# A change to a kernel

A Trainium2 kernel in raw Bass. Each change is traced through the code before it is run; then its result is given, and at the end why.

## The inputs

From the reference program:

~~~python
kernel_name = 'mk_macaron_d2_jaxref_r8_0cad33'
~~~

The reference program's inputs, by name, type and shape:

~~~text
L0_attn_x: float32 [4, 256, 512]
L0_attn_wq: float32 [512, 512]
L0_attn_wk: float32 [512, 128]
L0_attn_wv: float32 [512, 128]
L0_attn_wo: float32 [512, 512]
L0_ffn_gate_w: float32 [8, 512]
L0_ffn_base_w: float32 [512, 512]
L0_ffn_base_b: float32 [512]
L0_ffn_lora_A: float32 [8, 16, 512]
L0_ffn_lora_B: float32 [8, 512, 16]
L1_attn_in_proj_w: float32 [18560, 512]
L1_attn_conv_w: float32 [10240, 1, 4]
L1_attn_conv_b: float32 [10240]
L1_attn_dt_bias: float32 [128]
L1_attn_D: float32 [128]
L1_attn_norm_w: float32 [8192]
L1_attn_out_proj_w: float32 [512, 8192]
L1_ffn_W_gate: float32 [1376, 512]
L1_ffn_W_up: float32 [1376, 512]
L1_ffn_W_down: float32 [512, 1376]
~~~

## The kernel

This version passes the check below. Parts that the changes do not touch are left out, as marked.

~~~python
from contextlib import ExitStack
import numpy as np
import concourse.bass as bass
from concourse import mybir
ALU = mybir.AluOpType
ACT = mybir.ActivationFunctionType
F32 = mybir.dt.float32
F32R = mybir.dt.float32r
BF16 = mybir.dt.bfloat16
AX = mybir.AxisListType
P = 128
B, S, D = 4, 256, 512
KC = D // P
NT = B * S // P
EPS = 1e-5
E, R = 8, 16
# ... lines 17 to 21 left out
NF = -(-F // P)
MH, MP, NG, NST = 128, 64, 8, 128
INTER = MH * MP
TPG = INTER // NG // P
GROUP = INTER // NG
SLOTA, SLOTB = 6, 4
# ... lines 28 to 35 left out
def build(nc, x_in, w0_in, b0_in, lb_in, wqkv_in, wo_in, fa_in, fb_in, ma_in, mb_in, dtw_in, chp_in, cst_in, out):
# ... lines 37 to 123 left out
    oacc = place("oacc", [P, NT, D], F32)
# ... lines 125 to 144 left out
    rstd = place("rstd", [P, NT], F32)
# ... lines 146 to 148 left out
    ps = ctx.enter_context(nc.psum_tensor("ps", [P, 8, 512], F32))
# ... lines 150 to 154 left out
    def sem(name):
        return ctx.enter_context(nc.semaphore(name))
    x_in_s = [sem(f"x_loaded{t}") for t in range(NT)]
    cst_in_s = sem("constants_loaded")
    chp_s = sem("params_loaded")
    w0_s = [sem(f"w0_loaded{kc}") for kc in range(KC)]
    lb_s, wq_s, wo_s, b0_s = (sem(n) for n in ("lb_loaded", "wqkv_loaded", "wo_loaded", "b0_loaded"))
    wres_hi, wres_lo = sem("resident_hi"), sem("resident_lo")
    w0_hi, w0_lo = sem("w0_hi"), sem("w0_lo")
    const_b = sem("bf16_constants")
    pads = sem("pads_cleared")
    x_new = sem("x_tile_updated")
    ln_var, ln_rstd, ln_norm, ln_tp, ln_hi, ln_lo = (
        sem(n) for n in ("ln_variance", "ln_rstd", "ln_normalized", "ln_transposed", "ln_hi", "ln_lo"))
    dve_step = sem("dve_step")
    act_step = sem("act_step")
    l0_bias, l0_mm, l0_max, l0_exp, l0_lw = (sem(n) for n in ("l0_bias", "l0_products", "l0_max", "l0_exp", "l0_lw"))
    l0_lwt, l0_lwhi, l0_lwlo, l0_lora = (sem(n) for n in ("l0_lw_transposed", "l0_lw_hi", "l0_lw_lo", "l0_lora"))
    a_proj, a_v, a_rope, a_qkt, a_qt, a_kt = (
        sem(n) for n in ("a_projected", "a_v_ready", "a_rope_ready", "a_qk_transposed", "a_qT_ready", "a_kT_ready"))
    a_qh, a_ql, a_kh, a_kl, a_pt2 = (
        sem(n) for n in ("a_q_hi", "a_q_lo", "a_k_hi", "a_k_lo", "a_probsT_second_ready"))
    a_s, a_nm, a_exp, a_rc, a_p, a_tr, a_pt, a_pv, a_ohi, a_olo, a_o = (
        sem(n) for n in ("a_scores", "a_negmax", "a_exp", "a_recip", "a_probs", "a_probs_transposed", "a_probsT_ready",
                         "a_pv", "a_out_hi", "a_out_lo", "a_out_projected"))
    rawA_s = [sem(f"rawA_loaded{i}") for i in range(SLOTA)]
    rawB_s = [sem(f"rawB_loaded{i}") for i in range(SLOTB)]
    A_hi, A_lo, B_hi, B_lo = (sem(n) for n in ("wA_hi", "wA_lo", "wB_hi", "wB_lo"))
    f_gu, f_g, f_h, f_hh, f_hl = (
        sem(n) for n in ("f_gate_up", "f_silu", "f_hidden", "f_hidden_hi", "f_hidden_lo"))
    m_dtp, m_dts, m_dtd, m_dtt, m_dA, m_cst, m_csf, m_end, m_u, m_wdt, m_erow, m_ctt, m_ctok, m_scr = (
        sem(n) for n in ("m_dt_product", "m_dt_act", "m_dt_ready", "m_dt_transposed", "m_dA", "m_cumsum", "m_cs_ready",
                         "m_to_chunk_end", "m_chunk_end_decay", "m_end_weights", "m_start_decay", "m_cs_transposed",
                         "m_cs_tokens", "m_scratch_written"))
    m_dttok = sem("m_dt_tokens")
    m_in, m_acc, m_tap, m_conv, m_gate = (
        sem(n) for n in ("m_in_product", "m_conv_start", "m_conv_taps", "m_conv_silu", "m_gate_silu"))
    m_cb, m_cbm, m_exp, m_s, m_tr, m_xdt = (
        sem(n) for n in ("m_cb_product", "m_cb_masked", "m_exp", "m_s", "m_x_transposed", "m_xdt"))
    m_rows = [sem(f"m_rows_loaded{i}") for i in range(2)]
    m_y, m_yx, m_yg, m_yhi, m_ylo, m_sq, m_ss, m_out, m_osum = (
        sem(n) for n in ("m_y", "m_y_skip", "m_y_gated", "m_y_hi", "m_y_lo", "m_sq", "m_sumsq", "m_out_product",
                         "m_out_summed"))
# ... lines 198 to 204 stand in the diff
    XB = [0, 0, 8, 16, 24, 24 + NT * NG]
    A0M = 2 * 2 * NF
    A0G = A0M + 1
    NA_G = 2 + 2 * TPG
    A0F = A0G + NG * NA_G
    B0G = 2 * NF
    B0F = B0G + NG * TPG
    GCH = 2 * NA_G
    XCH = 4 + 2 * TPG
    OB = 2 * NF
    DN = [0, OB + NT * NG * TPG // 2]
# ... lines 216 to 222 stand in the diff
    def ln_steps(i, k):
        steps = {1 + j: (k, AHEAD + j) for j in range(NT - AHEAD)}
        if i == 0:
            steps.update({NF + 2 + j: (k + 1, j) for j in range(AHEAD)})
        return steps
# ... lines 228 to 243 left out
    def _(sp):
# ... lines 245 to 256 left out
        def load_A(n, src, g=0, per=0):
            slot, m = n % SLOTA, n - SLOTA
# ... lines 259 to 264 left out
            sp.dma_start(rawA[:, slot, :], src).then_inc(rawA_s[slot], 16)
        def load_B(n, src, g=0, per=0):
            slot, m = n % SLOTB, n - SLOTB
# ... lines 268 to 273 left out
            sp.dma_start(rawB[:, slot, :], src).then_inc(rawB_s[slot], 16)
# ... lines 275 to 288 left out
        def mamba_rows(v, g):
            k = g * TPG + v
            if not (isinstance(k, int) and k < 2):
                sp.wait_ge(m_y, 2 * (k - 1) + FREE)
            h = slice(2 * k, 2 * k + 2) if isinstance(k, int) else bass.ds(2 * k, 2)
            sp.dma_start(eb[:, v % 2, :, :, :], scr[h].partition_broadcast(P)).then_inc(m_rows[v % 2], 16)
        def step(v, g, last=False):
            for i in step_tiles(v, last):
                mamba_A(i, g)
            if not (last and v == TPG - 1):
                mamba_rows(*next_step(v, g))
            if v % 2 == 0 and not (last and v == TPG - 2):
                mamba_B(v + 2, g)
                mamba_B(v + 3, g)
# ... lines 303 to 311 left out
        sp.dma_start(scr[:, NT:NT + B, :], erow[:, :, :]).then_inc(m_scr, 16)
# ... lines 313 to 323 left out
        for t in range(NT):
            sp.wait_ge(x_new, XB[5] + NT + t + 1)
# ... lines 326 to 328 left out
    def _(pool):
# ... lines 330 to 343 left out
        nc.gpsimd.tensor_scalar(bh[:, :], bh[:, :], 0.5, None, ALU.mult).then_inc(const_b, 1)
        pool.wait_ge(const_b, 1)
        def bias(i, k):
            for t in range(NT + AHEAD - 3):
                layer_rstd(*ln_tile(k, t + 3))
                if t < NT:
                    pool.wait_ge(ln_norm, 8 * k + t + 1)
                    nc.gpsimd.tensor_tensor(x[:, t, :], x[:, t, :], bh[:, :], ALU.add).then_inc(l0_bias, 1)
# ... lines 352 to 388 left out
        for n in range(16 * B):
# ... lines 390 to 398 left out
            nc.gpsimd.tensor_tensor(sl, sl, r, ALU.mult).then_inc(a_p, 1)
            if b + 1 < B and 3 <= s < 7:
                key_lo(b + 1, s - 3)
        def lo_A(n, g=0, per=0):
            pool.wait_ge(A_hi, g * per + n + 1)
            slot = n % SLOTA
            nc.gpsimd.tensor_tensor(wAl[:, slot, :], rawA[:, slot, :], wAh[:, slot, :].bitcast(F32),
                                    ALU.subtract).then_inc(A_lo, 1)
        def lo_B(n, g=0, per=0):
            pool.wait_ge(B_hi, g * per + n + 1)
            slot = n % SLOTB
# ... lines 410 to 414 left out
        def swiglu(i, k, a0, b0):
# ... lines 416 to 420 left out
            layer_rstd(k, AHEAD + 1)
# ... lines 422 to 435 left out
        for t in range(AHEAD, NT):
# ... lines 437 to 441 left out
        def square(v, g, p):
            pool.wait_ge(m_yg, 2 * (g * TPG + v) + p + 1 + FREE)
            half = slice(512 * p, 512 * p + 512)
            y = gt[:, v % 2, half]
            if v == 0:
                pool.wait_ge(m_ss, g + FREE)
                nc.gpsimd.tensor_tensor(sq[:, half], y, y, ALU.mult).then_inc(m_sq, 1)
            else:
                k = g * 2 * (TPG - 1) + 2 * (v - 1) + p + 1
                pool.wait_ge(m_sq, 2 * (g * TPG + v) + p + FREE)
                nc.gpsimd.tensor_tensor(sqt[:, :], y, y, ALU.mult).then_inc(m_sqt, 1)
                pool.wait_ge(m_sqt, k)
                nc.gpsimd.tensor_tensor(sq[:, half], sq[:, half], sqt[:, :], ALU.add).then_inc(m_sq, 1)
        def rstd_of(g):
# ... lines 456 to 465 stand in the diff
            if v % 2 == 1 and not (last and v == TPG - 1):
                lo_B(B0G + v + 1, g, TPG)
                lo_B(B0G + v + 2, g, TPG)
            if last and v == TPG - 1:
                for u in range(4):
                    lo_A(A0F + u)
                lo_B(B0F)
            if v == 0 and not first:
# ... lines 474 to 485 stand in the diff
        pool.sem_inc(m_rstd, FREE)
        step(0, 0, first=True)
        step(1, 0)
        with pool.Fori(0, NG - 1) as g:
# ... lines 490 to 496 stand in the diff
        rstd_of(NG - 1)
        swiglu(1, 5, A0F, B0F)
    @block.scalar
    def _(act):
        def layer_hi(k, t, bank):
            act.wait_ge(ln_tp, 8 * k + t + 1)
            nc.scalar.activation(xTh[:, :, t * P:(t + 1) * P], ps[:, bank, :].rearrange("p (k t) -> p k t", k=KC),
                                 ACT.Copy).then_inc(ln_hi, 1)
        for kc in range(KC):
            act.wait_ge(w0_s[kc], 16)
            nc.scalar.activation(w0h[:, kc, :], w0raw[:, kc, :], ACT.Copy).then_inc(w0_hi, 1)
# ... lines 508 to 510 left out
        nc.scalar.activation(lbh[:, :], lb_raw[:, :], ACT.Copy).then_inc(wres_hi, 1)
        act.wait_ge(cst_in_s, 16)
        nc.scalar.activation(identb[:, :], ident, ACT.Copy).then_inc(act_step, 1)
        for j in range(4):
            nc.scalar.activation(negb[:, j, :], cst[:, C_NEG:C_NEG + P], ACT.Copy).then_inc(act_step, 1)
        def hi_A(n, g=0, per=0):
            act.wait_ge(rawA_s[n % SLOTA], g * (16 * per // SLOTA) + after_slot_fill(n, SLOTA))
            nc.scalar.activation(wAh[:, n % SLOTA, :], rawA[:, n % SLOTA, :], ACT.Copy).then_inc(A_hi, 1)
        def hi_B(n, g=0, per=0):
            act.wait_ge(rawB_s[n % SLOTB], g * (16 * per // SLOTB) + after_slot_fill(n, SLOTB))
            nc.scalar.activation(wBh[:, n % SLOTB, :], rawB[:, n % SLOTB, :], ACT.Copy).then_inc(B_hi, 1)
        def experts(i, k):
            for t in range(-1, NT + AHEAD - 1):
                if t + 1 < NT + AHEAD and (k, t) != (0, -1):
                    layer_hi(*ln_tile(k, t + 1), 1)
                if 0 <= t - 1 < NT:
# ... lines 527 to 530 left out
                    nc.scalar.activation(lwTh[:, n % 2, :], ps[:, 0, 0:P], ACT.Copy).then_inc(l0_lwhi, 1)
                if 0 <= t < NT:
                    act.wait_ge(l0_max, 8 * i + t + 1)
                    nc.scalar.activation(e2[:, t % 2, :], v8[:, t % 2, 0:1], ACT.Exp, bias=v8[:, t % 2, 1:2],
                                         scale=-1.0).then_inc(l0_exp, 1)
                if i == 0 and t == 2:
                    act.wait_ge(wq_s, 16)
                    nc.scalar.activation(wqh[:, :, :], wqraw[:, :, :], ACT.Copy).then_inc(wres_hi, 1)
                if i == 0 and t == 4:
                    act.wait_ge(wo_s, 16)
                    nc.scalar.activation(woh[:, :, :], worh[:, :, :], ACT.Copy).then_inc(wres_hi, 1)
# ... lines 542 to 546 left out
        def key_hi(b, j):
# ... lines 548 to 552 left out
            nc.scalar.activation(kBD[b % 2][rows, 0, :, j, :], kT[rows, :, b * S:(b + 1) * S],
                                 ACT.Copy).then_inc(a_kh, 1)
        for t in range(NT + 1):
            if AHEAD <= t + 1 < NT:
                layer_hi(1, t + 1, 0)
            if 0 <= t < NT:
                act.wait_ge(a_proj, t + 1)
                act.wait_ge(pads, 1)
                nc.scalar.activation(vv[:, t, :, HD:2 * HD],
                                     ps[:, 3 + 2 * (t % 2), 256:384].rearrange("p (h d) -> p h d", d=HD),
                                     ACT.Copy).then_inc(a_v, 1)
            if 0 <= t - 1 < NT:
                act.wait_ge(a_qkt, t)
                for m in range(2):
                    nc.scalar.activation((xTh, xTl)[m][:, :, (t - 1) * P:t * P],
                                         ps[:, 6 + m, :].rearrange("p (k t) -> p k t", k=4),
                                         ACT.Copy).then_inc(a_qt, 1)
            if 0 <= t < NT:
# ... lines 571 to 573 left out
                nc.scalar.activation(qk[:, t % 2, 0:NH, 0:HD].bitcast(F32R), qs[:, t % 2, :, :],
                                     ACT.Copy).then_inc(a_qh, 1)
# ... lines 576 to 578 left out
        for n in range(N + LAG + 2):
            n3 = n - LAG
            if 0 <= n3 < 16 * B and n3 % 16 >= 8:
# ... lines 582 to 584 left out
                nc.scalar.activation(PT[:, 1, n3 % 4, :, :], ps[:, 7, :].rearrange("p (j q) -> p j q", j=4),
                                     ACT.Copy).then_inc(a_pt2, 1)
            if n >= LAG + 2 and (n - LAG - 2) % 4 == 3:
# ... lines 588 to 591 left out
                nc.scalar.activation(oTh[:, 2 * (u % 2):2 * (u % 2) + 2, :],
                                     ps[:, 1, 0:256].rearrange("p (k t) -> p k t", k=2),
                                     ACT.Copy).then_inc(a_ohi, 1)
            if n < 16 * B:
                b, s = n // 16, n % 16
                nk = 1 + s // 8
                bank = 2 + 2 * (n % 2)
# ... lines 599 to 611 left out
        def swiglu(i, k, a0, b0):
# ... lines 613 to 616 left out
            for s in range(2 * NF):
# ... lines 618 to 632 left out
                nc.scalar.activation(hh[:, n % 2, :], hs[:, n % 2, :], ACT.Copy).then_inc(f_hh, 1)
# ... lines 634 to 648 left out
        nc.scalar.activation(dts[:, 2, :], dts[:, 1, :], ACT.Exp, scale=-1.0).then_inc(m_dts, 1)
        act.wait_ge(m_dts, 3)
        nc.scalar.activation(dts[:, 1, :], dts[:, 2, :], ACT.Ln, bias=1.0).then_inc(m_dts, 1)
        def fetch_params(slot, g):
# ... lines 653 to 657 left out
            nc.scalar.activation(gpar[:, slot, 0:TPG * PX], px, ACT.Copy).then_inc(m_par, 1)
            nc.scalar.activation(gpar[:, slot, TPG * PX:], pbc, ACT.Copy).then_inc(m_par, 1)
        def fetch_starts(to, g, n):
            heads = slice(2 * TPG * g, 2 * TPG * g + n) if isinstance(g, int) else bass.ds(g * (2 * TPG), n)
            nc.scalar.activation(to[:, :, :], ctok[:, :, heads], ACT.Copy).then_inc(m_par, 1)
# ... lines 663 to 668 left out
        def conv_start(g, c, slot):
            n = conv_index(g, c)
            k = conv_index(0, c)
            act.wait_ge(m_in, g * GCH + c + 1)
            if not (isinstance(g, int) and g == 0 and k < 2):
                act.wait_ge(m_conv, n - 1)
            nc.scalar.activation(work[:, k % 2, :], ps[:, c % 3, :], ACT.Identity, bias=param(slot, c // 2, 4),
                                 scale=param(slot, c // 2, 3)).then_inc(m_acc, 1)
        def conv_silu(g, c):
            k = conv_index(0, c)
            tile, half = c // 2, slice(512 * (c % 2), 512 * (c % 2) + 512)
            act.wait_ge(m_tap, 3 * conv_index(g, c) + 3)
            if tile < 2:
                dst = (bT, cT)[tile][:, half]
                if not (isinstance(g, int) and g == 0):
                    act.wait_ge(m_cb, g * B)
            else:
                v = (tile - 2) // 2
                dst = xc[:, v % 2, half]
                if not (isinstance(g, int) and g * TPG + v < 2):
                    act.wait_ge(m_yg, 2 * (g * TPG + v - 1) + FREE)
            nc.scalar.activation(dst, work[:, k % 2, :], ACT.Silu).then_inc(m_conv, 1)
        def gate_silu(g, c):
            v = (c // 2 - 2) // 2
            act.wait_ge(m_in, g * GCH + c + 1)
            if not (isinstance(g, int) and g * TPG + v < 2):
                act.wait_ge(m_ylo, 2 * (g * TPG + v - 1) + FREE)
                act.wait_ge(m_sq, 2 * (g * TPG + v - 1) + FREE)
            nc.scalar.activation(gt[:, v % 2, 512 * (c % 2):512 * (c % 2) + 512], ps[:, c % 3, :],
                                 ACT.Silu).then_inc(m_gate, 1)
        def spans(v, g, p):
            k = g * TPG + v
            act.wait_ge(m_rows[v % 2], 16 * (g * (TPG // 2) + v // 2 + 1))
            for h in range(2):
                for t in range(4 * p, 4 * p + 4):
                    start = gc1[:, t, h:h + 1] if v == 0 else gc0[:, t, 2 * v + h:2 * v + h + 1]
                    last = nc.scalar.activation(eb[:, v % 2, h, t, :], eb[:, v % 2, h, t, :], ACT.Relu, bias=start,
                                                scale=-1.0)
            last.then_inc(m_neg, 1)
        def decay_exp(v, g, p):
            act.wait_ge(m_neg, 2 * (g * TPG + v) + p + 1)
            e = eb[:, v % 2, :, 4 * p:4 * p + 4, :].rearrange("p h t q -> p h (t q)")
            nc.scalar.activation(e, e, ACT.Exp, scale=-1.0).then_inc(m_exp, 1)
        def y_hi(g, v, p):
            k = g * TPG + v
            act.wait_ge(m_yg, 2 * k + p + 1 + FREE)
            act.wait_ge(m_out, g * (NT * TPG // 2) + OB + NT * (v // 2) - 4 + 4 * p)
# ... lines 716 to 726 stand in the diff
            gate = [c for c in todo if c not in conv]
            slot = 0
            tiles = step_tiles(v, last)
            if v == 0:
                act.wait_ge(m_yhi, 2 * g * TPG + FREE)
# ... lines 732 to 737 left out
            elif v == TPG - 1 and not last:
                slot = 1
# ... lines 740 to 742 left out
            if last and v == TPG - 1:
# ... lines 744 to 746 left out
                y_hi(g, v, 0)
                y_hi(g, v, 1)
                return
            vn = next_step(v, g)
            conv_start(gn, conv[0], slot)
            spans(*vn, 0)
# ... lines 753 to 772 stand in the diff
            gate_silu(gn, gate[1])
            decay_exp(*vn, 0)
            decay_exp(*vn, 1)
# ... lines 776 to 784 stand in the diff
        conv_start(0, 1, 1)
        for a in range(2):
            act.wait_ge(m_dtt, a + 1)
            nc.scalar.activation(dtt[:, 4 * a:4 * a + 4, :], ps[:, 6 + a, :].rearrange("p (t h) -> p t h", t=4),
                                 ACT.Copy).then_inc(m_dttok, 1)
        conv_silu(0, 0)
        conv_silu(0, 1)
        conv_start(0, 2, 1)
        conv_start(0, 3, 1)
        for a in range(2):
            act.wait_ge(m_cst, a + 1)
            nc.scalar.activation(csf[:, 4 * a:4 * a + 4, :], ps[:, 4 + a, :].rearrange("p (t l) -> p t l", t=4),
                                 ACT.Copy).then_inc(m_csf, 1)
# ... lines 798 to 800 left out
        nc.scalar.activation(wdt[:, :, :], ps[:, 3, :].rearrange("p (b h) -> p b h", b=B), ACT.Exp).then_inc(m_u, 1)
        for a in range(2):
            act.wait_ge(m_ctt, a + 1)
            nc.scalar.activation(ctok[:, 4 * a:4 * a + 4, :], ps[:, 6 + a, :].rearrange("p (t h) -> p t h", t=4),
                                 ACT.Copy).then_inc(m_ctok, 1)
# ... lines 806 to 809 left out
        spans(0, 0, 0)
        spans(0, 0, 1)
        decay_exp(0, 0, 0)
        decay_exp(0, 0, 1)
        conv_silu(0, 2)
        conv_silu(0, 3)
        hi_A(A0G + 5)
        conv_start(0, 4, 1)
        conv_start(0, 5, 1)
# ... lines 819 to 822 left out
        act.sem_inc(m_yhi, FREE)
        step(0, 0, first=True)
        step(1, 0, first=True)
# ... lines 826 to 834 left out
    def _(dve):
# ... lines 836 to 840 left out
        def layer_stats(k, t):
# ... lines 842 to 844 left out
            else:
                dve.wait_ge(x_new, XB[k] + t + 1)
            link(nc.vector.bn_stats(bst[:, s, :], x[:, t, :]))
            link(nc.vector.bn_aggr(bmv[:, s, :], bst[:, s, :]))
            nc.vector.tensor_scalar(brs[:, s:s + 1], bmv[:, s, 1:2], EPS, None, ALU.add).then_inc(ln_var, 1)
        def layer_norm(k, t):
# ... lines 851 to 854 left out
            nc.vector.tensor_scalar(work[:, s, :], x[:, t, :], bmv[:, s, 0:1], brs[:, s:s + 1],
                                    ALU.subtract, ALU.mult).then_inc(ln_norm, 1)
# ... lines 857 to 861 left out
        def layer(k, first, end, bank, update=None):
            for t in range(first, end + 2):
                if update and t < NT:
                    update(t)
                if t < NT:
                    layer_stats(k, t)
                if first <= t - 1 < NT:
                    layer_norm(k, t - 1)
                if t - 2 >= first:
                    layer_lo(k, t - 2, bank + t % 2)
        def experts(i, k):
            for t in range(-1, NT + AHEAD - 1):
# ... lines 874 to 892 left out
                if 0 <= t - 2 < NT:
# ... lines 894 to 898 left out
                    nc.vector.scalar_tensor_tensor(out=x[:, m, HALF0:D], in0=ps[:, 5 + m % 3, 0:D - HALF0], scalar=0.5,
                                                   in1=x[:, m, HALF0:D], op0=ALU.mult,
                                                   op1=ALU.add).then_inc(x_new, 1)
# ... lines 902 to 906 left out
                if 0 <= t < NT:
                    s, bank = t % 2, 5 + t % 3
# ... lines 909 to 924 left out
                    nc.vector.scalar_tensor_tensor(
# ... lines 926 to 928 left out
                        op0=ALU.mult, op1=ALU.mult).then_inc(l0_lw, 1)
        dve.wait_ge(cst_in_s, 16)
        experts(0, 0)
        def rope(t):
# ... lines 933 to 953 left out
            nc.vector.tensor_tensor(qk[:, t % 2, NH:NH + NKV, :].rearrange("p h (w d) -> p h w d", w=2),
                                    rk[:, 8:16, :].unsqueeze(2).to_broadcast([P, NKV, 2, HD]),
                                    rs[:, 32:40, :].unsqueeze(2).to_broadcast([P, NKV, 2, HD]),
                                    ALU.add).then_inc(a_rope, 1)
        def attention():
# ... lines 959 to 976 left out
            for n in range(N + LAG + 4):
                if n < N:
                    nk = 1 + n % 16 // 8
                    bank = 2 + 2 * (n % 2)
                    dve.wait_ge(a_s, n + 1)
                    link(nc.vector.tensor_reduce(
                        mx[:, n % 2, :], ps[:, bank:bank + nk, :].rearrange("p c (j k) -> p j c k", j=4),
# ... lines 984 to 986 left out
                    nc.vector.tensor_scalar(nm[:, n % 2, :], mx[:, n % 2, :], -HD ** -0.5, None,
                                            ALU.mult).then_inc(a_nm, 1)
# ... lines 989 to 1007 left out
                if n >= LAG + 4 and (n - LAG - 4) % 8 == 7:
                    t = (n - LAG - 4) // 8
                    dve.wait_ge(a_o, t + 1)
                    nc.vector.tensor_tensor(x[:, t, :], ps[:, 0, :], x[:, t, :], ALU.add).then_inc(x_new, 1)
        attention()
        experts(1, 2)
# ... lines 1014 to 1022 stand in the diff
                layer_stats(k, AHEAD + 1)
            for s in range(2 * NF):
                n = 2 * NF * i + s
                dve.wait_ge(f_g, n + 1)
                dve.wait_ge(f_gu, 2 * n + 2)
                if n >= 2:
                    dve.wait_ge(f_hl, n - 1)
                nc.vector.tensor_tensor(hs[:, n % 2, :], ps[:, 2 * (n % 2) + 1, :], gs[:, n % 2, :],
                                        ALU.mult).then_inc(f_h, 1)
# ... lines 1032 to 1043 left out
                    layer_stats(k + 1, 0)
                    layer_norm(k + 1, 0)
                    layer_stats(k + 1, 1)
                if s % NF == NF - 1:
                    dve.wait_ge(m_out, DN[i] + s + 1)
                    for q in range(4):
# ... lines 1050 to 1060 stand in the diff
        link(nc.vector.scalar_tensor_tensor(out=dts[:, 0, :], in0=dts[:, 0, :], scalar=0.0, in1=dts[:, 1, :],
                                            op0=ALU.max, op1=ALU.add))
        nc.vector.tensor_scalar(dts[:, 0, :], dts[:, 0, :], 0.001, 100.0, ALU.max, ALU.min).then_inc(m_dtd, 1)
        def param(g, tile, which):
            if tile < 2:
                at = CP_BC + tile * PBC + which
                per = 2 * PBC
            else:
                at = (tile - 2) // 2 * PX + which
                per = TPG * PX
            if isinstance(g, int):
                at = at + g * per
                return chp[:, at:at + 1]
            return chp[:, bass.ds(g * per + at, 1)]
# ... lines 1075 to 1085 stand in the diff
                    dve.wait_ge(m_tap, 3 * n + j - 1)
                nc.vector.scalar_tensor_tensor(out=acc[:, :, j:S], in0=src[:, :, 0:S - j],
# ... lines 1088 to 1094 stand in the diff
            nc.vector.tensor_copy(cbO[:, b, :], ps[:, bank, P:2 * P]).then_inc(m_cbm, 1)
        def scale_x(v, g, p):
            k = g * TPG + v
            dve.wait_ge(m_tr, 2 * k + p + 1)
            h = slice(2 * k, 2 * k + 2) if isinstance(g, int) else bass.ds(2 * k, 2)
            src = ps[:, TBANK[p], :].rearrange("p (t h d) -> p t h d", t=4, h=2)
            nc.vector.tensor_tensor(xdt[:, 4 * p:4 * p + 4, :].rearrange("p t (h d) -> p t h d", h=2), src,
                                    dtt[:, 4 * p:4 * p + 4, h].unsqueeze(3).to_broadcast([P, 4, 2, MP]), ALU.mult)
            nc.vector.tensor_tensor(xo[:, 2 * p:2 * p + 2, :].rearrange("p t (h d) -> p t h d", h=2), src[:, 0:4:2],
                                    wdt[:, 2 * p:2 * p + 2, h].unsqueeze(3).to_broadcast([P, 2, 2, MP]),
                                    ALU.mult).then_inc(m_xdt, 1)
        def decay_off(v, g, p):
            k = g * TPG + v
            dve.wait_ge(m_rows[v % 2], 16 * (g * (TPG // 2) + v // 2 + 1))
            if v == 0:
                dve.wait_ge(m_cbm, B * (g + 1))
            e = eb[:, v % 2, :, NT + 2 * p:NT + 2 * p + 2, :].rearrange("p h t q -> p h (t q)")
            w = cbO[:, 2 * p:2 * p + 2, :].rearrange("p t q -> p (t q)")
            nc.vector.tensor_tensor(e, e, w.unsqueeze(1).to_broadcast([P, 2, 2 * P]), ALU.mult)
        def decay(v, g, p):
# ... lines 1115 to 1117 left out
            nc.vector.tensor_tensor(e, e, w.unsqueeze(1).to_broadcast([P, 2, 4 * P]), ALU.mult).then_inc(m_s, 1)
        def skip(g, v, p):
            k = 2 * (g * TPG + v) + p
            half = slice(512 * p, 512 * p + 512)
            dve.wait_ge(m_y, k + 1 + FREE)
            nc.vector.scalar_tensor_tensor(out=xc[:, v % 2, half], in0=xc[:, v % 2, half],
                                           scalar=param(g, 2 + 2 * v, 5), in1=ps[:, YBANK[p], :], op0=ALU.mult,
                                           op1=ALU.add).then_inc(m_yx, 1)
        def gate(g, v, p):
            k = 2 * (g * TPG + v) + p
            half = slice(512 * p, 512 * p + 512)
            dve.wait_ge(m_yx, k + 1 + FREE)
            dve.wait_ge(m_gate, k + 1)
            nc.vector.tensor_tensor(gt[:, v % 2, half], xc[:, v % 2, half], gt[:, v % 2, half],
                                    ALU.mult).then_inc(m_yg, 1)
        def y_lo(g, v, p):
            half = slice(512 * p, 512 * p + 512)
            dve.wait_ge(m_yhi, 2 * (g * TPG + v) + p + 1 + FREE)
# ... lines 1136 to 1147 stand in the diff
                nc.vector.tensor_tensor(oacc[:, t, :], ps[:, OBANK[t % 3], :], oacc[:, t, :],
                                        ALU.add).then_inc(m_osum, 1)
        def mean_square(g, bank):
            dve.wait_ge(m_ss, g + 1 + FREE)
            nc.vector.tensor_scalar(ss[:, :], ps[:, bank, 0:NT], 1.0 / GROUP, EPS, ALU.mult,
                                    ALU.add).then_inc(m_var, 1)
        def step(v, g, last=False, first=False):
# ... lines 1155 to 1166 stand in the diff
            gate(g, v, 0)
            skip(g, v, 1)
            gate(g, v, 1)
            if len(conv) > 2:
                taps(gn, conv[2])
            y_lo(g, v, 0)
            if len(conv) > 2:
                taps(gn, conv[3])
            y_lo(g, v, 1)
            if len(conv) > 2:
                taps(gn, conv[4])
                taps(gn, conv[5])
                for b in range(B):
                    mask_cb(gn, b)
            if more:
                vn = next_step(v, g)
                decay_off(*vn, 0)
                decay_off(*vn, 1)
                scale_x(*vn, 0)
                scale_x(*vn, 1)
            if v % 2 == 1:
                for t in range(4 if more else NT):
                    evacuate(v, g, t)
            if more:
                decay(*vn, 0)
                decay(*vn, 1)
            else:
                mean_square(g, 5)
        taps(0, 0)
        taps(0, 1)
        dve.wait_ge(m_dttok, 2)
        nc.vector.tensor_tensor(dA[:, :, :], dtt[:, :, :],
                                cst[:, C_A:C_A + MH].unsqueeze(1).to_broadcast([P, NT, MH]),
                                ALU.mult).then_inc(m_dA, 1)
        dve.wait_ge(m_u, 1)
        nc.vector.tensor_tensor(wdt[:, :, :], wdt[:, :, :], dtt[:, 0:NT:2, :], ALU.mult).then_inc(m_wdt, 1)
        for c in range(2, 6):
            taps(0, c)
        for b in range(B):
            mask_cb(0, b)
        dve.sem_inc(m_yg, FREE)
        dve.sem_inc(m_ylo, FREE)
        dve.sem_inc(m_yx, FREE)
        dve.sem_inc(m_osum, FREE)
        decay_off(0, 0, 0)
        decay_off(0, 0, 1)
        dve.wait_ge(m_wdt, 1)
        scale_x(0, 0, 0)
        scale_x(0, 0, 1)
# ... lines 1216 to 1226 stand in the diff
    def _(pe):
        def mm(o, l, r, start, end, **kw):
            return nc.tensor.matmul(o, l, r, start=start, stop=end, **kw)
        def product(o, lh, ll, rh, rl, start=True, end=True, **kw):
            passes = [(a, b) for l, r in ((lh, rh), (lh, rl), (ll, rh)) for a, b in zip(l, r)]
            for n, (a, b) in enumerate(passes):
                last = mm(o, a, b, start and n == 0, end and n == len(passes) - 1, **kw)
            return last
        def layer_transpose(k, t, bank, single):
# ... lines 1236 to 1239 left out
            for kc in range(KC):
                last = nc.tensor.transpose(ps[:, bank, kc * P:(kc + 1) * P], work[:, t % 2, kc * P:(kc + 1) * P], ident)
# ... lines 1242 to 1245 left out
        def experts(i, k):
# ... lines 1247 to 1262 left out
            for t in range(-1, NT + AHEAD - 1):
                if t + 1 < NT + AHEAD:
                    layer_transpose(*ln_tile(k, t + 1), 1, True)
                if 0 <= t < NT:
# ... lines 1267 to 1269 left out
                    if t >= 3:
                        pe.wait_ge(x_new, XB[k] + 8 * (k > 0) + t - 2)
# ... lines 1272 to 1289 left out
        def attention():
            pe.wait_ge(wres_lo, 9)
            pe.wait_ge(act_step, 5)
            pe.wait_ge(x_new, XB[1] + NT)
            for t in range(NT + 1):
# ... lines 1295 to 1307 left out
                if t >= 1:
# ... lines 1309 to 1314 left out
                    for m in range(10):
                        bank, at = ((6 + m // 4), m % 4) if m < 8 else (1, m - 8)
# ... lines 1317 to 1324 left out
            for n in range(N + LAG + 3):
                if n < N:
                    b, s = n // 16, n % 16
                    qc, tt, r = s // 8, s // 4 % 2, s % 4
                    bank = 2 + 2 * (n % 2)
# ... lines 1330 to 1372 left out
                if n >= LAG + 3 and (n - LAG - 3) % 8 == 7:
                    t = (n - LAG - 3) // 8
                    pe.wait_ge(a_olo, 2 * t + 2)
                    if t >= 1:
                        pe.wait_ge(x_new, XB[2] + t)
# ... lines 1378 to 1386 left out
        def swiglu(i, k, a0, b0):
# ... lines 1388 to 1391 left out
            pe.wait_ge(x_new, XB[k] + NT)
            for s in range(2 * NF + 1):
                n = 2 * NF * i + s
                if s < 2 * NF:
                    half = s // NF
                    if s % NF == 0:
                        pe.wait_ge(ln_lo, 8 * k + 4 + 4 * half)
# ... lines 1399 to 1414 left out
                if s >= 1:
                    m = s - 1
                    nb = b0 + m
                    if m % NF == 0 and (m > 0):
                        pe.wait_ge(x_new, XB[k] + 8 + 4)
                    pe.wait_ge(f_hl, n)
                    pe.wait_ge(B_lo, nb + 1)
                    slot = (n - 1) % 2
                    for q in range(4):
                        cols = slice(q * P, (q + 1) * P)
                        last = product(ps[:, 4 + q, :], [hh[:, slot, cols]], [hl[:, slot, cols]],
# ... lines 1426 to 1429 left out
        def in_chunk(g, c):
            tile, half = c // 2, c % 2
            n = A0G + tile
            if half == 0:
                pe.wait_ge(A_lo, g * NA_G + n + 1)
            if not (isinstance(g, int) and g == 0 and c < 3):
# ... lines 1436 to 1443 left out
                    pe.wait_ge(m_gate, gp * 2 * TPG + (ptile - 3) // 2 * 2 + p % 2 + 1)
            wh, wl = wA(n)
            cols = slice(512 * half, 512 * half + 512)
            return product(ps[:, c % 3, :], wh, wl, [xTh[:, kc, cols] for kc in range(KC)],
                           [xTl[:, kc, cols] for kc in range(KC)])
# ... lines 1449 to 1461 stand in the diff
        def transposes(v, g, p):
# ... lines 1463 to 1473 stand in the diff
            last.then_inc(m_tr, 1)
        def y_products(v, g, p):
            k = g * TPG + v
            pe.wait_ge(m_s, 2 * k + p + 1)
            pe.wait_ge(m_xdt, 2 * k + p + 1)
            pe.wait_ge(m_yx, 2 * k + p - 1 + FREE)
            halves = [(h, slice(MP * h, MP * h + MP)) for h in range(2)]
            for q in range(2):
                b = 2 * p + q
                first, second = slice(q * S, q * S + P), slice(q * S + P, q * S + S)
                for h, rows in halves:
                    mm(ps[rows, YBANK[p], first], xdt[:, 2 * b, rows], eb[:, v % 2, h, 2 * b, :], True, True,
                       tile_position=(0, MP * h))
                for h, rows in halves:
                    mm(ps[rows, YBANK[p], second], xdt[:, 2 * b + 1, rows], eb[:, v % 2, h, 2 * b + 1, :], True, False,
                       tile_position=(0, MP * h))
                for h, rows in halves:
# ... lines 1491 to 1497 stand in the diff
                pe.wait_ge(B_lo, B0G + g * TPG + v + 1)
            pe.wait_ge(m_ylo, 2 * k + half + 1 + FREE)
# ... lines 1500 to 1509 stand in the diff
                last = product(ps[:, OBANK[t % 3], :], [yTh[:, q, cols] for q in range(2)],
                               [yTl[:, q, cols] for q in range(2)], [wBh[:, q, :] for q in nb],
                               [wBl[:, q, :] for q in nb])
                last.then_inc(m_out, 1)
        def sum_squares(g, bank):
            pe.wait_ge(m_sq, 2 * TPG * (g + 1) + FREE)
            pe.wait_ge(m_osum, 32 * g + 24 + 6 + FREE)
            for t in range(NT):
                last = mm(ps[:, bank, t:t + 1], sq[:, t * P:(t + 1) * P], ones, True, True)
            last.then_inc(m_ss, 1)
        def step(v, g, last=False, first=False):
            gn, todo = step_chunks(v, g, last)
            more = not (last and v == TPG - 1)
            if more:
                chunk(gn, todo[0])
                chunk(gn, todo[1])
            if v % 2 == 0 and not first:
                vp, gp = (v - 1, g) if v else (TPG - 1, g - 1)
                out_products(vp, gp, 1)
                if v == 0:
                    sum_squares(gp, 4)
            y_products(v, g, 0)
            y_products(v, g, 1)
            for c in todo[2:7]:
                chunk(gn, c)
            if v == TPG - 1 and more:
                bc(gn, 0)
                bc(gn, 1)
                chunk(gn, todo[7])
                bc(gn, 2)
                bc(gn, 3)
            if more:
                transposes(*next_step(v, g), 0)
                transposes(*next_step(v, g), 1)
            if v % 2 == 1:
                out_products(v, g, 0, not more)
            if not more:
                out_products(v, g, 1)
                sum_squares(g, 5)
        pe.wait_ge(A_lo, A0M + 1)
        pe.wait_ge(ln_lo, 8 * 4 + AHEAD)
        chunk(0, 0)
        pe.wait_ge(x_new, XB[4] + NT)
        wh, wl = wA(A0M)
        for half in range(2):
            if half:
                for t in range(AHEAD, NT):
                    layer_transpose(4, t, 3 + t % 2, False)
                pe.wait_ge(ln_lo, 40)
            cols = slice(512 * half, 512 * half + 512)
            last = product(ps[:, 6 + half, :], wh, wl, [xTh[:, kc, cols] for kc in range(KC)],
# ... lines 1561 to 1576 left out
        mm(ps[:, 3, :].rearrange("p (b h) -> p b h", b=B), low, dA[:, 0:NT:2, :], True, True).then_inc(m_end, 1)
        chunk(0, 4)
        for a in range(2):
            pe.wait_ge(m_csf, a + 1)
            pe.wait_ge(m_dttok, a + 1)
            for t in range(4):
                last = nc.tensor.transpose(ps[:, 6 + a, t * P:(t + 1) * P], csf[:, 4 * a + t, :], ident)
            last.then_inc(m_ctt, 1)
# ... lines 1585 to 1595 stand in the diff
        with pe.Fori(0, NG - 1) as g:
            for v in range(1, TPG):
                step(v, g)
            step(0, g + 1)
        for v in range(1, TPG):
            step(v, NG - 1, last=True)
# ... lines 1602 to 1624 left out
def kernel(**inputs):
# ... lines 1626 to 1659 left out
    conv = _np.concatenate([cw, cbias], 2)
# ... lines 1661 to 1679 left out
~~~

## The check

Each version is built for the chip and then run in the instruction-level simulator with its race detector on. The run must end, and the outputs must be finite and agree with the reference within bounds. A version can fail by a data race, a semaphore race, a deadlock, NaN or inf, wrong values, a read of memory that it has not written, or a refusal by the build. The simulator fills memory that was never written with NaN and refuses most reads of bytes that still belong to an earlier tile.

## Change 1, to the kernel above

~~~diff
--- before.py
+++ after.py
@@ -198,7 +198,6 @@
     m_sqt = sem("m_square")
     m_neg = sem("m_decay_exponent")
     m_rstd = sem("m_rstd")
-    m_scaled = sem("m_out_scaled")
     m_var = sem("m_mean_square")
     m_par = sem("m_params")
     out_s = sem("out_stored")
@@ -216,7 +215,8 @@
     FREE = 2
     OBANK = (7, 3, 4)
     YBANK = (5, 6)
-    TBANK = (3, 4)
+    TBANK = YBANK
+    CBANK = (3, 4)
     AHEAD = 4
     def ln_tile(k, t):
         return (k, t) if t < NT else (k + 1, t - NT)
@@ -456,10 +456,6 @@
             pool.wait_ge(m_var, g + 1 + FREE)
             nc.gpsimd.tensor_tensor(rstd[:, :], ss[:, :], cst[:, C_POW:C_POW + NT],
                                     ALU.pow).then_inc(m_rstd, 1)
-        def add_out(g, t):
-            pool.wait_ge(m_scaled, NT * g + t + 1)
-            pool.wait_ge(x_new, XB[4] + NT * (g + 1))
-            nc.gpsimd.tensor_tensor(x[:, t, :], x[:, t, :], oacc[:, t, :], ALU.add).then_inc(x_new, 1)
         def step(v, g, last=False, first=False):
             for i in step_tiles(v, last):
                 lo_A(A0G + i, g, NA_G)
@@ -474,12 +470,6 @@
                 rstd_of(g - 1)
             square(v, g, 0)
             square(v, g, 1)
-            if v == 0 and not first:
-                for t in range(4):
-                    add_out(g - 1, t)
-        def step1_adds(g):
-            for t in range(4, NT):
-                add_out(g, t)
         lo_A(A0G + 5)
         pool.sem_inc(m_sq, FREE)
         pool.sem_inc(m_var, FREE)
@@ -490,7 +480,6 @@
             for v in range(2, TPG):
                 step(v, g)
             step(0, g + 1)
-            step1_adds(g)
             step(1, g + 1)
         for v in range(2, TPG):
             step(v, NG - 1, last=True)
@@ -716,11 +705,6 @@
             half = slice(512 * p, 512 * p + 512)
             nc.scalar.activation(yTh[:, v % 2, half], gt[:, v % 2, half], ACT.Copy,
                                  scale=param(0, 2 + 2 * v, 6)).then_inc(m_yhi, 1)
-        def scale_out(g, t):
-            act.wait_ge(m_rstd, g + 1 + FREE)
-            act.wait_ge(m_osum, 32 * g + 24 + t + 1 + FREE)
-            nc.scalar.activation(oacc[:, t, :], oacc[:, t, :], ACT.Copy,
-                                 scale=rstd[:, t:t + 1]).then_inc(m_scaled, 1)
         def step(v, g, last=False, first=False):
             gn, todo = step_chunks(v, g, last)
             conv = [c for c in todo if c < 4 or (c // 2) % 2 == 0]
@@ -753,20 +737,25 @@
             conv_start(gn, conv[1], slot)
             for i in tiles[len(tiles) // 2:]:
                 hi_A(A0G + i, g, NA_G)
-            spans(*vn, 1)
-            if v == 1 and not first:
-                for t in range(4, NT):
-                    scale_out(g - 1, t)
-            conv_silu(gn, conv[0])
-            conv_silu(gn, conv[1])
-            y_hi(g, v, 0)
-            for c in range(2, len(conv), 2):
-                conv_start(gn, conv[c], slot)
-                conv_start(gn, conv[c + 1], slot)
-                if c == 2:
-                    y_hi(g, v, 1)
-                conv_silu(gn, conv[c])
-                conv_silu(gn, conv[c + 1])
+            if len(conv) > 2:
+                conv_silu(gn, conv[0])
+                conv_start(gn, conv[2], slot)
+                conv_silu(gn, conv[1])
+                conv_start(gn, conv[3], slot)
+                y_hi(g, v, 0)
+                y_hi(g, v, 1)
+                conv_silu(gn, conv[2])
+                conv_start(gn, conv[4], slot)
+                conv_silu(gn, conv[3])
+                conv_start(gn, conv[5], slot)
+                spans(*vn, 1)
+                conv_silu(gn, conv[4])
+                conv_silu(gn, conv[5])
+            else:
+                spans(*vn, 1)
+                conv_silu(gn, conv[0])
+                conv_silu(gn, conv[1])
+                y_hi(g, v, 0)
             gate_silu(gn, gate[0])
             if len(conv) == 2:
                 y_hi(g, v, 1)
@@ -776,9 +765,6 @@
             if v % 2 == 1:
                 hi_B(B0G + v + 1, g, TPG)
                 hi_B(B0G + v + 2, g, TPG)
-            if v == 0 and not first:
-                for t in range(4):
-                    scale_out(g - 1, t)
         fetch_params(1, 0)
         act.wait_ge(m_par, 2)
         conv_start(0, 0, 1)
@@ -1014,9 +1000,9 @@
         def swiglu(i, k):
             steps = ln_steps(i, k)
             if i == 1:
-                layer(k, 0, AHEAD, 0, last_update)
+                layer(k, 0, AHEAD, 0, lambda t: update(NG - 1, t))
                 for t in range(AHEAD + 2, NT):
-                    last_update(t)
+                    update(NG - 1, t)
             else:
                 layer_stats(k, AHEAD)
                 layer_norm(k, AHEAD)
@@ -1050,11 +1036,6 @@
                         t = 4 * (s // NF) + q
                         nc.vector.scalar_tensor_tensor(out=x[:, t, :], in0=ps[:, 4 + q, :], scalar=0.5, in1=x[:, t, :],
                                                        op0=ALU.mult, op1=ALU.add).then_inc(x_new, 1)
-        def last_update(t):
-            dve.wait_ge(m_rstd, NG + FREE)
-            dve.wait_ge(m_osum, 32 * NG - 8 + t + 1 + FREE)
-            nc.vector.scalar_tensor_tensor(out=x[:, t, :], in0=oacc[:, t, :], scalar=rstd[:, t:t + 1],
-                                           in1=x[:, t, :], op0=ALU.mult, op1=ALU.add).then_inc(x_new, 1)
         swiglu(0, 3)
         layer(4, AHEAD, NT, 3)
         dve.wait_ge(m_dts, 4)
@@ -1075,11 +1056,11 @@
         def conv_index(g, c):
             tile = c // 2
             return g * XCH + (c if tile < 2 else 4 + (tile - 2) // 2 * 2 + c % 2)
-        def taps(g, c):
+        def taps(g, c, which=(1, 2, 3)):
             n, k = conv_index(g, c), conv_index(0, c)
             acc = work[:, k % 2, :].rearrange("p (b l) -> p b l", b=2)
             src = ps[:, c % 3, :].rearrange("p (b l) -> p b l", b=2)
-            for j in range(1, 4):
+            for j in which:
                 if j == 1:
                     dve.wait_ge(m_acc, n + 1)
                 else:
@@ -1088,7 +1069,7 @@
                                                scalar=param(g, c // 2, 3 - j), in1=acc[:, :, j:S],
                                                op0=ALU.mult, op1=ALU.add).then_inc(m_tap, 1)
         def mask_cb(g, b):
-            bank = YBANK[b % 2]
+            bank = CBANK[b % 2]
             dve.wait_ge(m_cb, B * g + b + 1)
             same = ps[:, bank, :].rearrange("p (s q) -> p s q", s=2)[:, :, 0:P]
             nc.vector.tensor_tensor(cbD[:, 2 * b:2 * b + 2, :], same, tri.unsqueeze(1).to_broadcast([P, 2, P]), ALU.mult)
@@ -1136,12 +1117,20 @@
             nc.vector.scalar_tensor_tensor(out=yTl[:, v % 2, half], in0=gt[:, v % 2, half],
                                            scalar=param(g, 2 + 2 * v, 6), in1=yTh[:, v % 2, half].bitcast(F32),
                                            op0=ALU.mult, op1=ALU.subtract).then_inc(m_ylo, 1)
+        def update(g, t):
+            if t % 4 == 0:
+                dve.wait_ge(m_rstd, g + 1 + FREE)
+            dve.wait_ge(m_osum, 32 * g + 24 + t + 1 + FREE)
+            nc.vector.scalar_tensor_tensor(out=x[:, t, :], in0=oacc[:, t, :], scalar=rstd[:, t:t + 1],
+                                           in1=x[:, t, :], op0=ALU.mult, op1=ALU.add).then_inc(x_new, 1)
         def evacuate(v, g, t):
             j = v // 2
             done = 8 * j + t + 1
             dve.wait_ge(m_out, g * (NT * TPG // 2) + OB + done)
             if j == 0:
-                dve.wait_ge(x_new, g * NT + XB[4] + t + 1)
+                if not (isinstance(g, int) and g == 0):
+                    update(g - 1, t)
+                    dve.wait_ge(x_new, g * NT + XB[4] + t + 1)
                 nc.vector.tensor_copy(oacc[:, t, :], ps[:, OBANK[t % 3], :]).then_inc(m_osum, 1)
             else:
                 dve.wait_ge(m_osum, 32 * g + done - 8 + FREE)
@@ -1155,12 +1144,17 @@
             gn, todo = step_chunks(v, g, last)
             conv = [c for c in todo if c < 4 or (c // 2) % 2 == 0]
             more = not (last and v == TPG - 1)
+            drain = v % 2 == 0 and not first
+            before = (v - 1, g) if v else (TPG - 1, g - 1)
             if more:
                 taps(gn, conv[0])
-                taps(gn, conv[1])
-            if v % 2 == 0 and not first:
-                for t in range(4, NT):
-                    evacuate(*((v - 1, g) if v else (TPG - 1, g - 1)), t)
+                taps(gn, conv[1], (1,))
+                if drain:
+                    evacuate(*before, 4)
+                taps(gn, conv[1], (2, 3))
+            if drain:
+                for t in range(5, NT):
+                    evacuate(*before, t)
                 if v == 0:
                     mean_square(g - 1, 4)
             skip(g, v, 0)
@@ -1216,11 +1210,14 @@
         decay(0, 0, 0)
         decay(0, 0, 1)
         step(0, 0, first=True)
+        step(1, 0)
+        step(2, 0)
         with dve.Fori(0, NG - 1) as g:
-            for v in range(1, TPG):
+            for v in range(3, TPG):
                 step(v, g)
-            step(0, g + 1)
-        for v in range(1, TPG):
+            for v in range(3):
+                step(v, g + 1)
+        for v in range(3, TPG):
             step(v, NG - 1, last=True)
         swiglu(1, 5)
     @block.tensor
@@ -1449,13 +1446,13 @@
         def chunk(g, c):
             in_chunk(g, c).then_inc(m_in, 1)
         def bc(g, b):
-            bank = YBANK[b % 2]
+            bank = CBANK[b % 2]
             if b >= 2:
                 pe.wait_ge(m_cbm, B * g + b - 1)
             else:
                 pe.wait_ge(m_conv, XCH * g + 4)
                 if not (isinstance(g, int) and g == 0):
-                    pe.wait_ge(m_yx, g * (2 * TPG) - 1 + b + FREE)
+                    pe.wait_ge(m_osum, 32 * g - 8 + FREE)
             o = b * S
             mm(ps[:, bank, 0:256], bT[:, o:o + P], cT[:, o:o + S], True, True)
             mm(ps[:, bank, 256:384], bT[:, o + P:o + S], cT[:, o + P:o + S], True, True).then_inc(m_cb, 1)
@@ -1463,11 +1460,7 @@
             k = g * TPG + v
             pe.wait_ge(m_conv, g * XCH + 4 + 2 * v + p + 1)
             if not (isinstance(k, int) and k == 0):
-                pe.wait_ge(m_xdt, 2 * k + p - 1)
-                if v % 2 == 1:
-                    pe.wait_ge(m_osum, 32 * g + 8 * (v // 2) + FREE)
-                if v == 1:
-                    pe.wait_ge(m_var, g + FREE)
+                pe.wait_ge(m_yx, 2 * k + p - 1 + FREE)
             for t in range(4):
                 cols = slice((4 * p + t) * P, (4 * p + t + 1) * P)
                 last = nc.tensor.transpose(ps[:, TBANK[p], t * P:(t + 1) * P], xc[:, v % 2, cols], ident)
@@ -1491,7 +1484,7 @@
                     last = mm(ps[rows, YBANK[p], second], xo[:, b, rows], eb[:, v % 2, h, NT + b, :], False, True,
                               tile_position=(0, MP * h))
             last.then_inc(m_y, 1)
-        def out_products(v, g, half, edge=False):
+        def out_products(v, g, half, last=False):
             k, j = g * TPG + v, v // 2
             nb = [(B0G + v - 1) % SLOTB, (B0G + v) % SLOTB]
             if half == 0:
@@ -1500,10 +1493,12 @@
             for t in range(4 * half, 4 * half + 4):
                 if t == 0:
                     pe.wait_ge(m_osum, 32 * g + 8 * j - 1 + FREE)
-                elif t in (1, 2) and not edge:
-                    pe.wait_ge(m_xdt, 2 * (k + 1) + t)
                 elif t in (1, 2):
                     pe.wait_ge(m_osum, 32 * g + 8 * j + FREE)
+                    if v == 1 and t == 2:
+                        pe.wait_ge(m_var, g + FREE)
+                    if v == TPG - 1 and not last:
+                        pe.wait_ge(m_cbm, B * (g + 2))
                 else:
                     pe.wait_ge(m_osum, 32 * g + 8 * j + t - 2 + FREE)
                 cols = slice(t * P, (t + 1) * P)
@@ -1585,11 +1580,11 @@
         for c in range(5, 8):
             chunk(0, c)
         pe.wait_ge(m_ctok, 2)
+        pe.wait_ge(m_u, 1)
         for b in range(B):
             bc(0, b)
         pe.sem_inc(m_y, FREE)
         pe.sem_inc(m_ss, FREE)
-        pe.wait_ge(m_u, 1)
         transposes(0, 0, 0)
         transposes(0, 0, 1)
         step(0, 0, first=True)
~~~

### Trace

1. Hunks in order.
 - `m_scaled` is removed.
 - `TBANK = YBANK` moves transposes from banks 3,4 to 5,6. `CBANK = (3, 4)` is new.
 - Pool loses `add_out`, `step1_adds` and their calls (x, oacc, x_new).
 - ACT loses `scale_out` (oacc, rstd, m_osum) and its step is reordered for `len(conv) > 2`.
 - DVE: `last_update` becomes `update(g, t)`. `taps` gains `which`, `mask_cb` uses CBANK, `evacuate` calls `update` for j=0, one evacuation sits between taps, and steps (1,0) and (2,0) are peeled.
 - PE: `bc` uses CBANK and waits m_osum. `transposes` waits m_yx, `out_products` has new waits on banks 3,4, and `pe.wait_ge(m_u, 1)` moves up.

2. Constants: TPG = 8192/8/128 = 8, NT = 8, KC = 4, XB[4] = 24, XB[5] = 24+64 = 88, XCH = 20. OBANK gives bank 7 to t=0,3,6, bank 3 to t=1,4,7 and bank 4 to t=2,5.

3. Banks 5,6: can a transpose overwrite y before `skip` reads it? `transposes` for step k waits `m_yx, 2 * k + p - 1 + FREE`. `skip` of step k-1, half p, brings m_yx to 2(k-1)+p+1+FREE, the same number. For k=1, p=0 that is 1+FREE, from skip(0,0,0). The reverse order is held by `pe.wait_ge(m_xdt, 2 * k + p + 1)` in `y_products`; m_xdt rises on the second of the two `scale_x` reads. At k=0 there is no yx wait, but bank 5 was read for csf (PE waited m_csf) and bank 6 for ctok (PE waited `m_ctok, 2`). Closed.

4. Does that form a cycle? PE issues y_products(k), then transposes(k+1), which needs skip(k). DVE reaches skip(k) after taps and drains, then scale_x(k+1). skip(k) needs only m_y(k), already issued. No cycle.

5. Banks 3,4 in `bc(g+1, b)`, run in PE step 7 of group g. Earlier users are out_products(5,g,·), evacuated as j=2, ending at m_osum 32g+24+FREE. The wait is 32(g+1)-8 = 32g+24. DVE meets it in step 6, where `before` is (5,g). b=2,3 wait m_cbm 4(g+1)+b-1, the mask two back on the same bank. At setup, bank 3 held the m_end product, read by the ACT Exp that raises m_u; that wait now precedes `bc(0, b)`. Bank 4 held csf input, covered by m_csf. m_u comes before m_ctok on ACT, so the earlier wait cannot block.

6. After bc, out_products(7,g,0) writes banks 3,4 at t=1,2. `pe.wait_ge(m_cbm, B * (g + 2))`: mask_cb(g+1,3) brings the count to 4(g+1)+4 = 4(g+2). DVE masks before its evacuations, and the masks themselves wait only for bc, issued earlier. In the last group `last` is `not more`, so no unattainable wait is emitted. Exact.

7. Bank 4 also holds sum_squares(g-1). It is written after m_osum 32(g-1)+30, which is t=5 evacuated. The next writer is out_products(1,g,0) at t=2, waiting `m_var, g + FREE`; mean_square(g-1) gives that value, and for g=0 the Pool preload does. Bank 3's t=1 waits m_osum 32g+FREE, which is t=7 evacuated. For t≥3 the t-2 wait names evacuation of t-3, the same bank. For t=0 the wait 8j-1 names old t=6.

8. First group: banks 3,4 hold bc(0,·), and out_products(1,0,0) waits m_osum FREE plus earlier waits. Is the mask read ordered? `dve.sem_inc` alone is no completion proof: the Trainium skill's PSUM page warns that increments on sequencer instructions may fire early. But PE has already passed y_products(0,0), whose m_xdt and m_s come from DVE instructions behind the masks, and the skill describes the DVE queue as strict FIFO with a pipeline flush after each op. Closed by `pe.wait_ge(m_s, ...)`.

9. `update`, group 1, t=0: m_rstd 1+FREE is what Pool's rstd_of(0) gives; the m_osum wait is 0+24+1+FREE, the j=3, t=0 evacuation. x_new was 32, becomes 33, and the following wait is 1·8+24+0+1 = 33. Group 7, t=7: 24+56+8 = 88, matching. The final updates run 89 to 96, and layer 5 stats wait 88+t+1. x_new is now raised only by DVE here. x, oacc, rstd and the copy target are SBUF, legal for DVE.

10. Same-engine hazards, since the drain is not a fence: oacc is read by update, then overwritten by tensor_copy; the x_new wait stands between. The same wait orders x against the next group's update. oacc read-after-write is held by m_osum. Could Pool overwrite rstd while DVE reads it? rstd_of(g) waits m_var from mean_square(g), far behind update(g-1,7), which was itself waited through x_new. For g=0 the dropped x_new wait protects nothing that the layer 4 stats wait had not covered.

11. DVE loop: steps (0,0),(1,0),(2,0) are peeled; each trip runs 3..7 of g, then 0..2 of g+1; the tail runs 3..7 of 7. All 64 steps appear once. Does step(2, 7) with last=False differ from PE's last=True? `step_chunks` is left out; printed uses of last guard only v=7 or v=6. `update` is a closure defined before `swiglu(1, 5)` runs.

12. Early drain: DVE runs evacuate(before, 4) between tap 1 and taps 2,3 of conv[1]. Its m_out comes after PE chunks 0,1 of this step, and t=4 needs m_osum 8j+2, done in the odd step. PE t=7 needs evacuation of t=4, which needs m_acc of conv[1]. ACT gets there through spans(vn,0), whose rows wait on m_y of the previous step. No cycle.

13. ACT step 7: start 0, start 1, silu 0, start 2, silu 1, start 3, y_hi 0, y_hi 1, silu 2, start 4, silu 3, start 5, spans 1, silu 4, silu 5. conv_start n waits m_conv n-1, which is silu n-2, always issued before; m_conv order is unchanged. y_hi 0,1 need gate 0,1, which DVE does after taps 0,1 only. taps 2 needs start 2, issued. y_lo 0,1 need y_hi 0,1, issued before silu 3. bc needs silu 3. gate_silu(6) needs y_lo and squares of step 6. Is the eb span late? `decay` waits m_exp after masks and evacuations, and `decay_exp` needs only the spans. It drains. y_hi's overwrite of yTh slot 1 waits m_out 24 at p=1, PE step 6's work.

14. Removed pieces: every visible m_scaled and last_update use goes. The wait PE had on m_xdt for banks 3,4 served transposes that no longer use them. Semaphore use falls, no buffer grows, and the two shorter queues (Pool, ACT) gain no waits. Last group: sum_squares(7,5) writes bank 5 after m_sq 128, behind the last skip.

15. No fault survives. The riskiest new access is out_products(7,g,0) writing banks 3,4 just after bc used them; `pe.wait_ge(m_cbm, B * (g + 2))` closes it. The rest of the doubt lies in left-out lines: step_chunks, and in_chunk's waits. The forecast is a pass.

Verdict before the run: it passes the check (chance of passing: 88 in 100).

### Result

The version failed with a data race.

~~~text
PsumBankConflict: PSUM bank conflict (core 0): DVE READ(ps) and the earlier PE WRITE(ps) both use PSUM bank 3, partitions 0-31, and nothing orders them: the earlier instruction is PE instruction #3656 and engine DVE is only synchronized with PE instructions through #3639.
Prior Instruction I-13400 :  PE Matmult wait:S[m_out_summed]>=R[PE_tmp_13397] out=[dt.float32@ps_set+1536:[[4096, 128], [1, 512]]] in=[dt.float32r@wBh_60_set:[[2048, 128], [1, 512]], dt.float32r@yTh_126_set+128:[[2048, 128], [1, 128]]] start_tensor_calc=True stop_tensor_calc=False tile_size=(128, 128) tile_position=(0, 0) 
Current Instruction I-7533 : DVE TensorTensor wait:S[m_cb_product]>=R[DVE_tmp_7530] out=[dt.float32@cbD_119_set+512:[[1024, 128], [1, 256]]] in=[dt.float32@ps_set+1536:[[4096, 128], [256, 2], [1, 128]], dt.float32@cst_52_set+128:[[976, 128], [0, 2], [1, 128]]] op=AluOpType.mult 
~~~

## Trying a fix

The DVE read is `mask_cb(g + 1, 2)`: `ps` offset 1536 is bank 3 and `cbD` offset 512 is b=2. The PE write takes `yTh` columns from 128, so it is t=1 of `out_products`. From #3639, the last product of `bc(gn, 2)`, two matmuls of `bc(gn, 3)`, eight transposes and six passes of t=0 lead to #3656: this is `out_products(7, g, 0)`. Its printed wait is m_out_summed, not m_cbm. Step 6 took the m_cbm guard as emitted, but `last = product(...)` rebinds the new parameter `last` at t=0, so `not last` is false at t=1 and t=2 and `pe.wait_ge(m_cbm, B * (g + 2))` never is emitted. The signature line set it off. The repair must give the flag a name that the loop does not assign; that restores the intended wait for both banks 3 and 4. Callers pass it by position.

~~~diff
--- before.py
+++ after.py
@@ -1485,5 +1485,5 @@
                               tile_position=(0, MP * h))
             last.then_inc(m_y, 1)
-        def out_products(v, g, half, last=False):
+        def out_products(v, g, half, edge=False):
             k, j = g * TPG + v, v // 2
             nb = [(B0G + v - 1) % SLOTB, (B0G + v) % SLOTB]
@@ -1498,5 +1498,5 @@
                     if v == 1 and t == 2:
                         pe.wait_ge(m_var, g + FREE)
-                    if v == TPG - 1 and not last:
+                    if v == TPG - 1 and not edge:
                         pe.wait_ge(m_cbm, B * (g + 2))
                 else:
~~~

With the flag intact, t=1 and t=2 of `out_products(7, g, 0)` wait for `mask_cb(g + 1, 3)`, whose count is 4(g+2), so both banks are read before they are written. The wait is new in effect and could deadlock, but what the masks need from PE, such as chunks and `bc` products, PE has already issued, and the last group skips it. Another race that the first one hid, likely resting on left-out lines, is the remaining risk; a pass is expected. Chance of passing: 88 in 100.

The patched version passed the check.

The run confirms that the race is gone and that the restored wait neither deadlocks nor uncovers another fault; the patched version was not run on a chip. The patch cures the fault. It gives up no part of the change: the change already meant t=1 and t=2 to wait for the masks. No other place needs mending. Both hunks form one rename and were run together.

## Why change 1 failed

The rule that decides the case is the one on the Trainium skill's PSUM page: accesses by two engines to one bank and quadrant must be ordered by a semaphore, because the chip does not arbitrate.

Before the change `mask_cb` read banks 5 and 6, which `out_products` never writes. Their next writer, `y_products`, waits m_xdt and m_s from DVE instructions behind the masks. A chip could give PSUM_COLLISION or masks read from overwritten scores (not run).

The trace in hindsight. Step 6 went wrong. It checked the number in `pe.wait_ge(m_cbm, B * (g + 2))` (correct) and the call's argument (`last` is `not more`), and assumed that the wait is emitted. The guard was never evaluated after one trip of the body. The signature, the assignment and the later `last.then_inc(m_out, 1)` are all printed, and the old parameter name `edge` did not collide. Step 15 then rested the pass on the same missing wait.

One smaller point. Step 14 gave m_sq as 128, but the wait in `sum_squares` is 2·8·8+FREE = 130. That slip does not bear on this failure.

To carry over. When a wait inside an unrolled loop is guarded by a Python name, evaluate that guard on the later trips as Python would, looking for an assignment to the same name in the body.
